# A change to a kernel

A Trainium2 kernel in Tile for eight cores. Each change is traced through the code before it is run; then its result is given, and at the end why.

## The reference

~~~python
import numpy as np
import jax
import jax.numpy as jnp
def _softmax(x, axis=-1):
    return jax.nn.softmax(x, axis=axis)
def _gelu(x):
    return jax.nn.gelu(x, approximate=True)
def _silu(x):
    return jax.nn.silu(x)
def _sigmoid(x):
    return jax.nn.sigmoid(x)
def _layernorm(x, axis=-1, eps=1e-5):
    m = jnp.mean(x, axis=axis, keepdims=True)
    v = jnp.var(x, axis=axis, keepdims=True)
    return (x - m) / jnp.sqrt(v + eps)
def _scatter_add(tgt, idx, src, axis=0):
    return tgt.at[idx].add(src)
def _segment_sum(src, seg, n):
    return jax.ops.segment_sum(src, seg, n)
kernel_name = 'mk_adj_resnorm_d2_adj_128_e95858'
def setup_float32(seed: int = 0):
    np.random.seed(seed)
    _w = jnp.asarray
    def _rec_inputs():
        import jax
        import jax.numpy as jnp
        _gk = jax.random.key(0)
        x = -0.000929 + 1 * jax.random.normal(jax.random.fold_in(_gk, 1), (3327, 128), jnp.float32)
        _w = (1.0 + jnp.arange(3327, dtype=jnp.float32)) ** -0.5
        _w = _w / _w.mean()
        _pij = jnp.clip(0.00480914 * _w[:, None] * _w[None, :], 0.0, 1.0)
        _a = jax.random.uniform(jax.random.fold_in(_gk, 2), (3327, 3327)) < _pij
        _a = jnp.logical_or(_a, jnp.eye(3327, dtype=bool))
        _af = _a.astype(jnp.float32)
        adj = _af
        return x, adj
    x, adj = _rec_inputs()
    def _L0_gnn_setup():
        import jax, jax.numpy as jnp
        import numpy as np
        N = 8192
        D = 128
        EDGE_P = 0.005
        key = jax.random.key(0)
        kx, ka, kb = jax.random.split(key, 3)
        x = jax.random.normal(kx, (N, D), dtype=jnp.float32)
        adj = (jax.random.uniform(ka, (N, N)) < EDGE_P).astype(jnp.float32)
        adj = jnp.maximum(adj, jnp.eye(N, dtype=jnp.float32))
        beta = jax.random.uniform(kb, (1,), dtype=jnp.float32)
        return {'x': x, 'adj': adj, 'beta': beta}
    _L0_gnn_all = _L0_gnn_setup()
    _L0_gnn_in = {k: v for k, v in _L0_gnn_all.items() if k in ('beta', )}
    del _L0_gnn_all
    def _L1_gnn_setup():
        import jax, jax.numpy as jnp
        import numpy as np
        N = 1024
        D = 128
        H = 8
        key = jax.random.key(0)
        ks = jax.random.split(key, 7)
        s = (D * H) ** (-0.5)
        return {'x': jax.random.normal(ks[0], (N, D), dtype=jnp.float32), 'spatial_encoding': jax.random.normal(ks[1], (N, N), dtype=jnp.float32), 'edge_encoding': jax.random.normal(ks[2], (N, N), dtype=jnp.float32), 'Wq': jax.random.normal(ks[3], (D * H, D), dtype=jnp.float32) * s, 'Wk': jax.random.normal(ks[4], (D * H, D), dtype=jnp.float32) * s, 'Wv': jax.random.normal(ks[5], (D * H, D), dtype=jnp.float32) * s, 'Wo': jax.random.normal(ks[6], (D, D * H), dtype=jnp.float32) * s}
    _L1_gnn_all = _L1_gnn_setup()
    _L1_gnn_in = {k: v for k, v in _L1_gnn_all.items() if k in ('Wq', 'Wk', 'Wv', 'Wo', )}
    del _L1_gnn_all
    return {
        "x": x,
        "adj": adj,
        "L0_gnn_beta": _L0_gnn_in["beta"],
        "L1_gnn_Wq": _L1_gnn_in["Wq"],
        "L1_gnn_Wk": _L1_gnn_in["Wk"],
        "L1_gnn_Wv": _L1_gnn_in["Wv"],
        "L1_gnn_Wo": _L1_gnn_in["Wo"],
    }
def reference_float32(x, adj, L0_gnn_beta, L1_gnn_Wq, L1_gnn_Wk, L1_gnn_Wv, L1_gnn_Wo):
    import jax
    import jax.numpy as jnp
    def _L0_gnn_ref(x, adj, beta):
        import jax, jax.numpy as jnp
        import numpy as np
        N = 8192
        D = 128
        EDGE_P = 0.005
        norm2 = jnp.linalg.norm(x, axis=1, keepdims=True)
        cos = beta[0] * (x @ x.T) / (norm2 @ norm2.T + 1e-07)
        masked = cos + (1.0 - adj) * -1000000000.0
        P = jax.nn.softmax(masked, axis=1)
        return P @ x
    def _L1_gnn_ref(x, spatial_encoding, edge_encoding, Wq, Wk, Wv, Wo):
        import jax, jax.numpy as jnp
        import numpy as np
        N = 1024
        D = 128
        H = 8
        n, d = x.shape
        h = Wq.shape[0] // d
        scale = d ** (-0.5)
        q = (x @ Wq.T).reshape(d, n, h)
        k = (x @ Wk.T).reshape(d, n, h)
        v = (x @ Wv.T).reshape(d, n, h)
        a = jnp.einsum('dnh,dmh->dnm', q, k) * scale
        a = a + spatial_encoding + edge_encoding
        a = jax.nn.softmax(a, axis=2)
        out = jnp.einsum('dnm,dmh->dnh', a, v)
        out = out.reshape(n, h * d)
        return out @ Wo.T
    x = _layernorm(x + _L0_gnn_ref(x, adj, L0_gnn_beta), axis=-1)
    x = _layernorm(x + _L1_gnn_ref(x, adj, adj, L1_gnn_Wq, L1_gnn_Wk, L1_gnn_Wv, L1_gnn_Wo), axis=-1)
    return x
def setup_inputs():
    return {k: jnp.asarray(v).astype(jnp.bfloat16) for k, v in setup_float32(0).items()}
def reference(**inputs):
    out = reference_float32(**{k: v.astype(jnp.float32) for k, v in inputs.items()})
    return jax.tree.map(lambda v: v.astype(jnp.bfloat16), out)
~~~

## The kernel

This version passes the check below. Lines that stand in the diff are not repeated here, as marked.

~~~python
import concourse.bass as bass
import concourse.tile as tile
from concourse import mybir
from concourse.masks import make_identity
from concourse.kernels.custom_comms.mesh import tile_mesh_allgather_device
N = 3327
NP = 3328
D = 128
H = 8
NT = 26
NBK = 8
BW = 416
HG = 4
# ... lines 14 to 37 stand in the diff
    wq, wk, wv, wo = ins["L1_gnn_Wq"], ins["L1_gnn_Wk"], ins["L1_gnn_Wv"], ins["L1_gnn_Wo"]
    out = outs[0]
    pid = nc.partition_id()
    r416 = pid * 416
    row_first = (r416 + 3326) % 3327
# ... lines 43 to 67 stand in the diff
            eng.dma_start(out=dst[1:104], in_=src[bass.ds(r416, 103), :])
        elif t < 3:
            eng.dma_start(out=dst[0:104], in_=src[bass.ds(r416 + (104 * t - 1), 104), :])
# ... lines 71 to 374 stand in the diff
        i0, nr = RT[t]
        p0 = 1 if t == 0 else 0
        g0 = i0 + p0 - 1
        eng = nc.sync if t % 2 == 0 else nc.scalar
# ... lines 379 to 383 stand in the diff
~~~

## The check

Each version is built for the chip and then run in the instruction-level simulator with its race detector on. The run must end, and the outputs must be finite and agree with the reference within bounds. A version can fail by a data race, a semaphore race, a deadlock, NaN or inf, wrong values, a read of memory that it has not written, or a refusal by the build. The simulator fills memory that was never written with NaN and refuses most reads of bytes that still belong to an earlier tile. Tile gives a tile its slot at its first write; tiles of one tag take their slots in the order in which the code first writes them, while other ready work may be reordered; a deadlock over slots is found when the kernel is built.

## Change 1, to the kernel above

~~~diff
--- before.py
+++ after.py
@@ -14,24 +14,17 @@
 GL = 417 * 128
 PAD = 144
 OTL = PAD + 53376
+CH = 416
 GROUPS = [list(range(8))]
 BF = mybir.dt.bfloat16
 F32 = mybir.dt.float32
 ACTF = mybir.ActivationFunctionType
 ALU = mybir.AluOpType
 AX = mybir.AxisListType
+PSUM = bass.MemoryType.PSUM
 RT = [(0, 104), (104, 104), (208, 104), (312, 105)]
 def input_shard_spec():
     return {}
-def layernorm(nc, pool, h, nr, out, mhalf):
-    st = pool.tile([128, 6], F32, name="ln_st")
-    mv = pool.tile([128, 2], F32, name="ln_mv")
-    rs = pool.tile([128, 1], F32, name="ln_rs")
-    nc.vector.bn_stats(out=st[:nr], in_=h)
-    nc.vector.bn_aggr(out=mv[:nr], in_=st[:nr])
-    nc.gpsimd.tensor_scalar(out=rs[:nr], in0=mv[:nr, 1:2], scalar1=1e-5, scalar2=None, op0=ALU.add)
-    nc.gpsimd.tensor_tensor(out=rs[:nr], in0=rs[:nr], in1=mhalf[:nr], op=ALU.pow)
-    nc.vector.tensor_scalar(out=out, in0=h, scalar1=mv[:nr, 0:1], scalar2=rs[:nr], op0=ALU.subtract, op1=ALU.mult)
 def kernel(tc, ins, outs):
     nc = tc.nc
     x, adj, beta = ins["x"], ins["adj"], ins["L0_gnn_beta"]
@@ -43,25 +36,38 @@
     row_last = (r416 + 415) % 3327
     off = 128 - pid * 16
     qkv_d = [nc.dram_tensor(n, [H, GL], BF) for n in ("q_scr", "k_scr", "v_scr")]
-    ot_d = nc.dram_tensor("o_scr", [H, OTL], BF)
+    ot_d = nc.dram_tensor("o_scr", [H + 1, OTL], F32)
     e_d = nc.dram_tensor("e_scr", [NBK, 128, NT * BW], BF)
-    persist = tc.alloc_tile_pool(name="persist", bufs=1)
+    pools = []
+    def mkpool(name, bufs, **kw):
+        p = tc.alloc_tile_pool(name=name, bufs=bufs, **kw)
+        pools.append(p)
+        return p
+    persist = mkpool("persist", 1)
+    lw = mkpool("lw", 1)
+    epool = mkpool("epool", 2)
+    qk = mkpool("qk", 2)
+    ps_s = mkpool("ps_s", 2, space=PSUM)
+    ps_v = mkpool("ps_v", 1, space=PSUM)
+    pro = tc.alloc_tile_pool(name="pro", bufs=1)
     ident = persist.tile([128, 128], BF, name="ident")
     make_identity(nc, ident[:])
-    sel = persist.tile([128, 4, 32], F32, name="sel")
-    nc.gpsimd.memset(sel[:], 0.0)
-    nc.gpsimd.affine_select(out=sel[:], in_=sel[:], compare_op=ALU.not_equal, fill=1.0, base=-8,
-                            pattern=[[-32, 4], [0, 32]], channel_multiplier=1)
     x1 = persist.tile([128, 4, D], F32, name="x1")
     woT = persist.tile([128, H, D], BF, name="woT")
     fin = persist.tile([128, 4, D], BF, name="fin")
-    zpad = persist.tile([8, PAD], BF, name="zpad")
-    nc.gpsimd.memset(zpad[:], 0.0)
-    nc.gpsimd.dma_start(out=ot_d[:, 0:PAD], in_=zpad[:])
-    nc.gpsimd.dma_start(out=ot_d[:, PAD + 16 * N:OTL], in_=zpad[:])
-    nc.gpsimd.memset(fin[:], 0.0)
     mhalf = persist.tile([128, 1], F32, name="mhalf")
-    nc.gpsimd.memset(mhalf[:], -0.5)
+    eps_l0 = persist.tile([128, 1], F32, name="eps_l0")
+    x_nat = persist.tile([128, NT, D], BF, name="x_nat")
+    xT = persist.tile([128, NP], BF, name="xT")
+    nb = persist.tile([128, NP], F32, name="nb")
+    xl = persist.tile([128, 4, D], BF, name="xl")
+    xlT = persist.tile([128, 4, 128], BF, name="xlT")
+    nl = persist.tile([128, 4], F32, name="nl")
+    beta_bc = persist.tile([128, 1], F32, name="beta_bc")
+    wT = [persist.tile([128, H, 128], BF, name=f"wT{i}") for i in range(3)]
+    bnext = persist.tile([128, D], F32, name="bnext")
+    bsend = persist.tile([128, D], F32, name="bsend")
+    bevery = persist.tile([128, 8, D], F32, name="bevery")
     def load_rows(dst, src, t, eng):
         if t == 0:
             eng.dma_start(out=dst[0:1], in_=src[bass.ds(row_first, 1), :])
@@ -71,304 +77,363 @@
         else:
             eng.dma_start(out=dst[0:104], in_=src[bass.ds(r416 + 311, 104), :])
             eng.dma_start(out=dst[104:105], in_=src[bass.ds(row_last, 1), :])
-    with tc.tile_pool(name="l0", bufs=1) as l0, tc.tile_pool(name="l0w", bufs=2) as l0w, \
-            tc.psum_pool(name="l0ps", bufs=2) as ps, tc.psum_pool(name="l0pt", bufs=2) as pt:
-        x_nat = l0.tile([128, NT, D], BF, name="x_nat")
-        nc.vector.memset(x_nat[:, NT - 1, :], 0.0)
-        nc.sync.dma_start(out=x_nat[:, 0:25, :], in_=x[0:3200, :].rearrange("(t p) c -> p t c", p=128))
-        nc.sync.dma_start(out=x_nat[0:127, 25, :], in_=x[3200:3327, :])
-        xl = l0.tile([128, 4, D], BF, name="xl")
-        nc.vector.memset(xl[:], 0.0)
-        for t in range(4):
-            load_rows(xl[:, t, :], x, t, nc.sync)
-        beta_sb = l0.tile([1, 1], BF, name="beta_sb")
-        nc.sync.dma_start(out=beta_sb[:], in_=beta[:].unsqueeze(0))
-        adjl = []
-        for t in range(4):
-            a = l0.tile([128, N], BF, name=f"adjl{t}")
-            load_rows(a, adj, t, nc.sync if t % 2 == 0 else nc.gpsimd)
-            adjl.append(a)
-        wn = []
-        for i, w in enumerate((wq, wk, wv)):
-            wt = l0.tile([128, 8, D], BF, name=f"w_nat{i}")
-            nc.gpsimd.dma_start(out=wt[:], in_=w[:, :].rearrange("(b p) c -> p b c", p=128))
-            wn.append(wt)
-        wo_nat = l0.tile([128, 1024], BF, name="wo_nat")
-        nc.gpsimd.dma_start(out=wo_nat[:], in_=wo[:, :])
-        ones_bf = l0.tile([128, 128], BF, name="ones_bf")
-        nc.vector.memset(ones_bf[:], 1.0)
-        xT = l0.tile([128, NP], BF, name="xT")
-        xsq = l0.tile([128, NP], BF, name="xsq")
+    def layernorm(h, nr, o):
+        st = lw.tile([128, 6], F32, name="ln_st")
+        mv = lw.tile([128, 2], F32, name="ln_mv")
+        rs = lw.tile([128, 1], F32, name="ln_rs")
+        nc.vector.bn_stats(out=st[:nr], in_=h)
+        nc.vector.bn_aggr(out=mv[:nr], in_=st[:nr])
+        nc.gpsimd.tensor_scalar(out=rs[:nr], in0=mv[:nr, 1:2], scalar1=1e-5, scalar2=None, op0=ALU.add)
+        nc.gpsimd.tensor_tensor(out=rs[:nr], in0=rs[:nr], in1=mhalf[:nr], op=ALU.pow)
+        nc.vector.tensor_scalar(out=o, in0=h, scalar1=mv[:nr, 0:1], scalar2=rs[:nr], op0=ALU.subtract, op1=ALU.mult)
+    def big(name):
+        return lw.tile([128, NP], BF, name=name, tag="big", bufs=4)
+    nc.vector.memset(x_nat[:, NT - 1, :], 0.0)
+    nc.vector.memset(xl[:], 0.0)
+    nc.sync.dma_start(out=x_nat[:, 0:13, :], in_=x[0:1664, :].rearrange("(t p) c -> p t c", p=128))
+    nc.scalar.dma_start(out=x_nat[:, 13:25, :], in_=x[1664:3200, :].rearrange("(t p) c -> p t c", p=128))
+    nc.sync.dma_start(out=x_nat[0:127, 25, :], in_=x[3200:3327, :])
+    load_rows(xl[:, 0, :], x, 0, nc.sync)
+    adj_l0 = big("adj_l0")
+    load_rows(adj_l0[:, 0:N], adj, 0, nc.scalar)
+    beta_sb = pro.tile([1, 1], BF, name="beta_sb")
+    nc.sync.dma_start(out=beta_sb[:], in_=beta[:].unsqueeze(0))
+    for t in range(1, 4):
+        load_rows(xl[:, t, :], x, t, nc.sync)
+    wn = []
+    for i, w in enumerate((wq, wk, wv)):
+        wt = pro.tile([128, 8, D], BF, name=f"w_nat{i}")
+        nc.sync.dma_start(out=wt[:], in_=w[:, :].rearrange("(b p) c -> p b c", p=128))
+        wn.append(wt)
+    wo_nat = pro.tile([128, 1024], BF, name="wo_nat")
+    nc.sync.dma_start(out=wo_nat[:], in_=wo[:, :])
+    nc.gpsimd.memset(mhalf[:], -0.5)
+    nc.gpsimd.memset(eps_l0[:], 1e-7)
+    nc.gpsimd.memset(fin[:], 0.0)
+    nc.gpsimd.memset(bnext[:], 0.0)
+    nc.gpsimd.memset(bsend[:], 0.0)
+    zpad = pro.tile([H + 1, PAD], F32, name="zpad")
+    nc.gpsimd.memset(zpad[:], 1.0)
+    nc.gpsimd.memset(zpad[0:H], 0.0)
+    nc.gpsimd.dma_start(out=ot_d[:, 0:PAD], in_=zpad[:])
+    nc.gpsimd.dma_start(out=ot_d[:, PAD + 16 * N:OTL], in_=zpad[:])
+    ones_bf = pro.tile([128, 128], BF, name="ones_bf")
+    nc.vector.memset(ones_bf[:], 1.0)
+    def stile(shape, dt):
+        return ps_s.tile(shape, dt, name="s", tag="s")
+    xsq = pro.tile([128, NP], BF, name="xsq")
+    for t0 in range(0, NT, 8):
+        n = min(8, NT - t0)
+        p = stile([128, 8, 128], BF)
+        for k in range(n):
+            nc.tensor.transpose(p[:, k, :], x_nat[:, t0 + k, :], ident[:])
+        src = p[:, 0:n, :].rearrange("p a b -> p (a b)")
+        nc.vector.tensor_copy(out=xT[:, t0 * 128:(t0 + n) * 128], in_=src)
+        nc.vector.tensor_mul(out=xsq[:, t0 * 128:(t0 + n) * 128], in0=xT[:, t0 * 128:(t0 + n) * 128],
+                             in1=xT[:, t0 * 128:(t0 + n) * 128])
+    nl2 = pro.tile([128, 4], F32, name="nl2")
+    sqj = pro.tile([128, 128], F32, name="sqj")
+    for t in range(4):
+        nc.scalar.activation(out=sqj[:], in_=xl[:, t, :], func=ACTF.Square, accum_out=nl2[:, t:t + 1])
+    nc.scalar.activation(out=nl[:], in_=nl2[:], func=ACTF.Sqrt)
+    for c0 in range(0, NP, 1536):
+        w = min(1536, NP - c0)
+        p = stile([128, 3, 512], F32)
+        for k in range(0, w, 512):
+            ww = min(512, w - k)
+            nc.tensor.matmul(p[:, k // 512, 0:ww], ones_bf[:], xsq[:, c0 + k:c0 + k + ww], start=True, stop=True)
+        nc.scalar.activation(out=nb[:, c0:c0 + w], in_=p[:].rearrange("p a b -> p (a b)")[:, 0:w], func=ACTF.Sqrt)
+    p = ps_v.tile([128, 4, 128], BF, name="misc", tag="misc")
+    for t in range(4):
+        nc.tensor.transpose(p[:, t, :], xl[:, t, :], ident[:])
+    nc.vector.tensor_copy(out=xlT[:], in_=p[:])
+    pb = ps_v.tile([128, 1], F32, name="misc", tag="misc")
+    nc.tensor.matmul(pb[:], ones_bf[0:1, :], beta_sb[:], start=True, stop=True)
+    nc.vector.tensor_copy(out=beta_bc[:], in_=pb[:])
+    def l0_mask(cs, adjt, nr, c0, w):
+        md = lw.tile([128, CH], F32, name="madd", bufs=2)
+        nc.gpsimd.tensor_scalar(out=md[:nr, 0:w], in0=adjt[:nr, c0:c0 + w], scalar1=1e9, scalar2=-1e9,
+                                op0=ALU.mult, op1=ALU.add)
+        nc.vector.scalar_tensor_tensor(out=cs[:nr, c0:c0 + w], in0=cs[:nr, c0:c0 + w], scalar=beta_bc[:nr],
+                                       in1=md[:nr, 0:w], op0=ALU.mult, op1=ALU.add)
+    def l0_softmax(st):
+        nr = st["nr"]
+        mx = lw.tile([128, 1], F32, name="mx")
+        nc.vector.tensor_reduce(out=mx[:nr], in_=st["mxs"][:nr], op=ALU.max, axis=AX.X, negate=True)
+        pr = big("pr")
+        nc.gpsimd.memset(pr[:, N:NP], 0.0)
+        sm = lw.tile([128, 1], F32, name="sm")
+        nc.scalar.activation(out=pr[:nr, 0:N], in_=st["cs"][:nr, 0:N], func=ACTF.Exp, bias=mx[:nr], scale=1.0,
+                             accum_out=sm[:nr])
+        st["pr"], st["sm"] = pr, sm
+        st["prT"] = lw.tile([128, NT, 106], BF, name="prT")
+    def l0_tr(st, t0, mk):
+        nr, n = st["nr"], min(8, NT - t0)
+        p = mk([128, 8, 128], BF)
+        for k in range(n):
+            nc.tensor.transpose(p[:, k, :nr], st["pr"][:nr, (t0 + k) * 128:(t0 + k + 1) * 128], ident[:nr, :nr])
+        nc.vector.tensor_copy(out=st["prT"][:, t0:t0 + n, :nr], in_=p[:, 0:n, :nr])
+    def l0_pv(st, t, mk):
+        nr = st["nr"]
+        po = mk([128, 128], F32)
+        for k in range(NT):
+            nc.tensor.matmul(po[:nr], st["prT"][:, k, :nr], x_nat[:, k, :], start=(k == 0), stop=(k == NT - 1))
+        rv = lw.tile([128, 1], F32, name="rv")
+        nc.vector.reciprocal(out=rv[:nr], in_=st["sm"][:nr])
+        hh = lw.tile([128, D], F32, name="hh")
+        nc.vector.scalar_tensor_tensor(out=hh[:nr], in0=po[:nr], scalar=rv[:nr], in1=xl[:nr, t, :],
+                                       op0=ALU.mult, op1=ALU.add)
+        layernorm(hh[:nr], nr, x1[:nr, t, :])
+        x1b = lw.tile([128, D], BF, name="x1b")
+        nc.vector.tensor_copy(out=x1b[:nr], in_=x1[:nr, t, :])
+        st["x1b"] = x1b
+    def l0_x1t(st, mk):
+        nr = st["nr"]
+        p = mk([128, 128], BF)
+        nc.tensor.transpose(p[:, :nr], st["x1b"][:nr], ident[:nr, :nr])
+        st["x1T"] = lw.tile([128, 128], BF, name="x1T")
+        nc.vector.tensor_copy(out=st["x1T"][:, :nr], in_=p[:, :nr])
+    def l0_qkv(st, t, i, k, mk, use_act):
+        nr, i0 = st["nr"], RT[t][0]
+        p = mk([128, 512], F32)
+        nc.tensor.matmul(p[:nr], st["x1T"][:, :nr], wT[i][:].rearrange("c h m -> c (h m)")[:, k * 512:(k + 1) * 512],
+                         start=True, stop=True)
+        qs = lw.tile([128, 4, 128], BF, name="qs", bufs=4)
+        o = qs[:nr].rearrange("p h m -> p (h m)")
+        if use_act:
+            nc.scalar.copy(out=o, in_=p[:nr])
+        else:
+            nc.vector.tensor_copy(out=o, in_=p[:nr])
+        nc.sync.dma_start(out=qkv_d[i][4 * k:4 * k + 4, i0 * 128:(i0 + nr) * 128].rearrange("h (i m) -> i h m", m=128),
+                          in_=qs[:nr])
+    def e_part(e, a, nr, s0, skip, t0, mk):
+        n = min(8, NT - t0)
+        p = mk([128, 8, 128], BF)
+        full = n if t0 + n < NT else n - 1
+        for k in range(n):
+            m0 = (t0 + k) * 128
+            mr = min(128, N - m0)
+            nc.tensor.transpose(p[:mr, k, :nr], a[:nr, m0:m0 + mr], ident[:nr, :nr])
+        w = nr - skip
+        nc.scalar.activation(out=e[:, t0:t0 + full, s0:s0 + w], in_=p[:, 0:full, skip:nr], func=ACTF.Exp, scale=2.0)
+        if full < n:
+            nc.scalar.activation(out=e[:127, NT - 1, s0:s0 + w], in_=p[:127, n - 1, skip:nr], func=ACTF.Exp, scale=2.0)
+    st0 = {"nr": RT[0][1]}
+    cs0 = lw.tile([128, NP], F32, name="cs")
+    st0["cs"] = cs0
+    st0["mxs"] = lw.tile([128, 8], F32, name="mxs")
+    nr = st0["nr"]
+    nc.scalar.activation(out=cs0[:nr, 0:N], in_=nb[:nr, 0:N], func=ACTF.Ln, scale=nl[:nr, 0:1], bias=eps_l0[:nr])
+    nc.scalar.activation(out=cs0[:nr, 0:N], in_=cs0[:nr, 0:N], func=ACTF.Exp, scale=-1.0)
+    for ci, c0 in enumerate(range(0, N, 3 * CH)):
+        w3 = min(3 * CH, N - c0)
+        p = stile([128, 3, 512], F32)
+        for k in range(0, w3, CH):
+            ww = min(CH, w3 - k)
+            nc.tensor.matmul(p[:nr, k // CH, 0:ww], xlT[:, 0, :nr], xT[:, c0 + k:c0 + k + ww], start=True, stop=True)
+        for k in range(0, w3, CH):
+            ww = min(CH, w3 - k)
+            c = c0 + k
+            nc.vector.tensor_mul(out=cs0[:nr, c:c + ww], in0=p[:nr, k // CH, 0:ww], in1=cs0[:nr, c:c + ww])
+            l0_mask(cs0, adj_l0, nr, c, ww)
+            nc.vector.tensor_reduce(out=st0["mxs"][:nr, c // CH:c // CH + 1], in_=cs0[:nr, c:c + ww], op=ALU.max, axis=AX.X)
+    l0_softmax(st0)
+    for t0 in range(0, NT, 8):
+        l0_tr(st0, t0, stile)
+    for i in range(3):
+        p = stile([128, 8, 128], BF)
+        for b in range(8):
+            nc.tensor.transpose(p[:, b, :], wn[i][:, b, :], ident[:])
+        nc.vector.tensor_copy(out=wT[i][:].rearrange("c h m -> c m h"), in_=p[:].rearrange("c b (q h) -> c (b q) h", h=H))
+    p = stile([128, 8, 128], BF)
+    for h in range(H):
+        nc.tensor.transpose(p[:, h, :], wo_nat[:].rearrange("o (m h) -> o h m", h=H)[:, h, :], ident[:])
+    nc.vector.tensor_copy(out=woT[:], in_=p[:])
+    l0_pv(st0, 0, stile)
+    l0_x1t(st0, stile)
+    for k in range(2):
+        for i in range(3):
+            l0_qkv(st0, 0, i, k, stile, i != 1)
+    e_own = epool.tile([128, NT, BW], BF, name="E")
+    nc.gpsimd.memset(e_own[:, NT - 1, :], 1.0)
+    for s in range(4):
+        nr = RT[s][1]
+        if s == 0:
+            a = adj_l0
+        else:
+            a = big("adj_own")
+            load_rows(a[:, 0:N], adj, s, nc.scalar)
         for t0 in range(0, NT, 8):
-            n = min(8, NT - t0)
-            p = pt.tile([128, 8, 128], BF, name="tr")
-            for k in range(n):
-                nc.tensor.transpose(p[:, k, :], x_nat[:, t0 + k, :], ident[:])
-            src = p[:, 0:n, :].rearrange("p a b -> p (a b)")
-            nc.vector.tensor_copy(out=xT[:, t0 * 128:(t0 + n) * 128], in_=src)
-            nc.scalar.activation(out=xsq[:, t0 * 128:(t0 + n) * 128], in_=src, func=ACTF.Square)
-        xlT = l0.tile([128, 4, 128], BF, name="xlT")
-        p = pt.tile([128, 8, 128], BF, name="tr")
-        for t in range(4):
-            nc.tensor.transpose(p[:, t, :], xl[:, t, :], ident[:])
-        nc.vector.tensor_copy(out=xlT[:], in_=p[:, 0:4, :])
-        nb = l0.tile([128, NP], F32, name="nb")
-        for c0 in range(0, NP, 1024):
-            w = min(1024, NP - c0)
-            p = ps.tile([128, 2, 512], F32, name="s")
-            for k in range(0, w, 512):
-                ww = min(512, w - k)
-                nc.tensor.matmul(p[:, k // 512, 0:ww], ones_bf[:], xsq[:, c0 + k:c0 + k + ww], start=True, stop=True)
-            nc.scalar.activation(out=nb[:, c0:c0 + w], in_=p[:].rearrange("p a b -> p (a b)")[:, 0:w], func=ACTF.Sqrt)
-        nl2 = l0.tile([128, 4], F32, name="nl2")
-        nl = l0.tile([128, 4], F32, name="nl")
-        sq_junk = l0.tile([128, 128], F32, name="sq_junk")
-        for t in range(4):
-            nc.scalar.activation(out=sq_junk[:], in_=xl[:, t, :], func=ACTF.Square, accum_out=nl2[:, t:t + 1])
-        nc.scalar.activation(out=nl[:], in_=nl2[:], func=ACTF.Sqrt)
-        pb = ps.tile([128, 2, 512], F32, name="s")
-        nc.tensor.matmul(pb[:, 0, 0:1], ones_bf[0:1, :], beta_sb[:], start=True, stop=True)
-        beta_bc = l0.tile([128, 1], F32, name="beta_bc")
-        nc.vector.tensor_copy(out=beta_bc[:], in_=pb[:, 0, 0:1])
-        wT = []
-        for i in range(3):
-            p = pt.tile([128, 8, 128], BF, name="tr")
-            for b in range(8):
-                nc.tensor.transpose(p[:, b, :], wn[i][:, b, :], ident[:])
-            wt = l0.tile([128, H, 128], BF, name=f"wT{i}")
-            nc.vector.tensor_copy(out=wt[:].rearrange("c h m -> c m h"),
-                                  in_=p[:].rearrange("c b (q h) -> c (b q) h", h=H))
-            wT.append(wt)
-        p = pt.tile([128, 8, 128], BF, name="tr")
-        for h in range(H):
-            nc.tensor.transpose(p[:, h, :], wo_nat[:].rearrange("o (m h) -> o h m", h=H)[:, h, :], ident[:])
-        nc.vector.tensor_copy(out=woT[:], in_=p[:])
-        x1T = l0.tile([128, 4, 128], BF, name="x1T")
-        for t in range(4):
-            nr = RT[t][1]
-            den = l0w.tile([128, N], F32, name="den")
-            nc.vector.tensor_scalar(out=den[:nr], in0=nb[:nr, 0:N], scalar1=nl[:nr, t:t + 1], scalar2=1e-7,
-                                    op0=ALU.mult, op1=ALU.add)
-            nc.vector.reciprocal(out=den[:nr], in_=den[:nr])
-            madd = l0w.tile([128, N], F32, name="madd")
-            nc.scalar.activation(out=madd[:nr], in_=adjl[t][:nr], func=ACTF.Copy, scale=1e9, bias=-1e9)
-            cs = l0w.tile([128, N], F32, name="cs")
-            for c0 in range(0, N, 1024):
-                w = min(1024, N - c0)
-                p = ps.tile([128, 2, 512], F32, name="s")
-                for k in range(0, w, 512):
-                    ww = min(512, w - k)
-                    nc.tensor.matmul(p[:nr, k // 512, 0:ww], xlT[:, t, :nr], xT[:, c0 + k:c0 + k + ww], start=True, stop=True)
-                nc.vector.tensor_tensor(out=cs[:nr, c0:c0 + w], in0=p[:nr].rearrange("p a b -> p (a b)")[:, 0:w],
-                                        in1=den[:nr, c0:c0 + w], op=ALU.mult)
-            nc.vector.scalar_tensor_tensor(out=cs[:nr], in0=cs[:nr], scalar=beta_bc[:nr], in1=madd[:nr],
-                                           op0=ALU.mult, op1=ALU.add)
-            mx = l0w.tile([128, 1], F32, name="mx")
-            nc.vector.tensor_reduce(out=mx[:nr], in_=cs[:nr], op=ALU.max, axis=AX.X, negate=True)
-            pr = l0w.tile([128, NP], BF, name="pr")
-            nc.gpsimd.memset(pr[:, N:NP], 0.0)
-            sm = l0w.tile([128, 1], F32, name="sm")
-            nc.scalar.activation(out=pr[:nr, 0:N], in_=cs[:nr], func=ACTF.Exp, bias=mx[:nr], scale=1.0, accum_out=sm[:nr])
-            prT = l0w.tile([128, NT, 106], BF, name="prT")
-            for t0 in range(0, NT, 8):
-                n = min(8, NT - t0)
-                p = pt.tile([128, 8, 128], BF, name="tr")
-                for k in range(n):
-                    nc.tensor.transpose(p[:, k, :nr], pr[:nr, (t0 + k) * 128:(t0 + k + 1) * 128], ident[:nr, :nr])
-                nc.vector.tensor_copy(out=prT[:, t0:t0 + n, :nr], in_=p[:, 0:n, :nr])
-            po = pt.tile([128, 128], F32, name="po", bufs=1)
-            for k in range(NT):
-                nc.tensor.matmul(po[:nr], prT[:, k, :nr], x_nat[:, k, :], start=(k == 0), stop=(k == NT - 1))
-            rv = l0w.tile([128, 1], F32, name="rv")
-            nc.vector.reciprocal(out=rv[:nr], in_=sm[:nr])
-            hh = l0w.tile([128, D], F32, name="hh")
-            nc.vector.scalar_tensor_tensor(out=hh[:nr], in0=po[:nr], scalar=rv[:nr], in1=xl[:nr, t, :],
-                                           op0=ALU.mult, op1=ALU.add)
-            layernorm(nc, l0w, hh[:nr], nr, x1[:nr, t, :], mhalf)
-            x1b = l0w.tile([128, D], BF, name="x1b")
-            nc.vector.tensor_copy(out=x1b[:nr], in_=x1[:nr, t, :])
-            p = pt.tile([128, 8, 128], BF, name="tr")
-            nc.tensor.transpose(p[:, 0, :nr], x1b[:nr], ident[:nr, :nr])
-            nc.vector.tensor_copy(out=x1T[:, t, :nr], in_=p[:, 0, :nr])
-            for i in range(3):
-                p = ps.tile([128, 2, 512], F32, name="s")
-                for k in range(2):
-                    nc.tensor.matmul(p[:nr, k, :], x1T[:, t, :nr],
-                                     wT[i][:].rearrange("c h m -> c (h m)")[:, k * 512:(k + 1) * 512], start=True, stop=True)
-                qs = l0w.tile([128, H, 128], BF, name="qs", bufs=4)
-                if i == 1:
-                    nc.vector.tensor_copy(out=qs[:nr].rearrange("p h m -> p (h m)"), in_=p[:nr].rearrange("p a b -> p (a b)"))
-                else:
-                    nc.scalar.copy(out=qs[:nr].rearrange("p h m -> p (h m)"), in_=p[:nr].rearrange("p a b -> p (a b)"))
-                i0 = RT[t][0]
-                nc.sync.dma_start(out=qkv_d[i][:, i0 * 128:(i0 + nr) * 128].rearrange("h (i m) -> i h m", m=128), in_=qs[:nr])
-    main = tc.alloc_tile_pool(name="main", bufs=1)
-    epool = tc.alloc_tile_pool(name="epool", bufs=2)
-    work = tc.alloc_tile_pool(name="work", bufs=4)
-    small = tc.alloc_tile_pool(name="small", bufs=2)
-    ps_s = tc.alloc_tile_pool(name="ps_s", bufs=2, space=bass.MemoryType.PSUM)
-    ps_v = tc.alloc_tile_pool(name="ps_v", bufs=1, space=bass.MemoryType.PSUM)
-    qT = main.tile([128, HG, NP], BF, name="qT")
-    kT = main.tile([128, HG, NP], BF, name="kT")
-    vA = main.tile([128, HG, NT, 128], BF, name="vA")
-    nc.gpsimd.memset(qT[:], 0.0)
-    nc.gpsimd.memset(kT[:], 1.0)
-    for hg in range(HG):
-        for j in range(4):
-            d = hg * 4 + j
-            nc.sync.dma_start(out=qT[32 * j:32 * j + 8, hg, 0:N], in_=qkv_d[0][:, bass.ds(off + d * N, N)])
-            nc.sync.dma_start(out=kT[32 * j:32 * j + 8, hg, 0:N], in_=qkv_d[1][:, bass.ds(off + d * N, N)])
-    def build_v(hg):
-        vT = small.tile([128, NP], BF, name="vT", bufs=1)
-        nc.gpsimd.memset(vT[:], 1.0)
+            e_part(e_own, a, nr, max(104 * s - 1, 0), 1 if s == 0 else 0, t0, stile)
+    tile_mesh_allgather_device(tc, e_d[:, :, :], e_own[:].rearrange("p a b -> p (a b)"), "R p f -> S R p f",
+                               replica_groups=GROUPS)
+    e_cur = epool.tile([128, NT, BW], BF, name="E")
+    nc.gpsimd.memset(e_cur[:, NT - 1, :], 1.0)
+    for s in range(4):
+        a = big("adj_b0")
+        nc.sync.dma_start(out=a[0:104, 0:N], in_=adj[104 * s:104 * s + 104, :])
+        for t0 in range(0, NT, 8):
+            e_part(e_cur, a, 104, 104 * s, 0, t0, stile)
+    pro.release()
+    work = mkpool("work", 5, reuse_waits="tile")
+    small = mkpool("small", 1, reuse_waits="tile")
+    def misc(shape, dt):
+        return ps_v.tile(shape, dt, name="misc", tag="misc")
+    def load_qk(hg):
+        qT = qk.tile([128, NP], BF, name="qT")
+        kT = qk.tile([128, NP], BF, name="kT")
+        vT = big("vT")
+        nc.gpsimd.memset(qT[:], 0.0)
+        nc.gpsimd.memset(kT[:], 1.0)
+        nc.gpsimd.memset(vT[:, 0:N], 1.0)
         nc.gpsimd.memset(vT[:, N:NP], 0.0)
         for j in range(4):
             d = hg * 4 + j
-            nc.gpsimd.dma_start(out=vT[32 * j:32 * j + 8, 0:N], in_=qkv_d[2][:, bass.ds(off + d * N, N)])
-        for t0 in range(0, NT, 8):
-            n = min(8, NT - t0)
-            p = ps_v.tile([128, 8, 128], BF, name="misc")
-            for k in range(n):
-                nc.tensor.transpose(p[:, k, :], vT[:, (t0 + k) * 128:(t0 + k + 1) * 128], ident[:])
-            nc.vector.tensor_copy(out=vA[:, hg, t0:t0 + n, :], in_=p[:, 0:n, :])
-    def load_adj_block(b):
-        tiles = []
-        for s in range(4):
-            a = work.tile([104, N], BF, name="adjb", bufs=4)
-            n0 = b * BW + s * 104
-            nr = min(104, N - n0)
-            nc.sync.dma_start(out=a[:nr], in_=adj[n0:n0 + nr, :])
-            tiles.append((a, nr))
-        return tiles
-    def build_e_start(b):
-        e = epool.tile([128, NT, BW], BF, name="E")
-        nc.gpsimd.memset(e[:, NT - 1, :], 1.0)
-        if b == NBK - 1:
-            nc.gpsimd.memset(e[:, :, BW - 1:BW], 1.0)
-        return e, load_adj_block(b)
-    def build_e_part(e, tiles, t0):
-        p = ps_v.tile([128, 2, 512], BF, name="misc")
-        nw = sum(nr for _, nr in tiles)
-        mr = 128
-        for k in range(2):
-            m0 = (t0 + k) * 128
-            mr = min(128, N - m0)
-            for s, (a, nr) in enumerate(tiles):
-                nc.tensor.transpose(p[:mr, k, s * 104:s * 104 + nr], a[:nr, m0:m0 + mr], ident[:nr, :nr])
-        if mr == 128:
-            nc.scalar.activation(out=e[:, t0:t0 + 2, 0:nw], in_=p[:, :, 0:nw], func=ACTF.Exp, scale=2.0)
-        else:
-            nc.scalar.activation(out=e[:, t0, 0:nw], in_=p[:, 0, 0:nw], func=ACTF.Exp, scale=2.0)
-            nc.scalar.activation(out=e[:mr, t0 + 1, 0:nw], in_=p[:mr, 1, 0:nw], func=ACTF.Exp, scale=2.0)
-    bsend = main.tile([128, D], F32, name="bsend")
-    nc.gpsimd.memset(bsend[:], 0.0)
-    bevery = main.tile([128, 8, D], F32, name="bevery")
-    bnext = main.tile([128, D], F32, name="bnext")
-    nc.gpsimd.memset(bnext[:], 0.0)
+            for i, tl in enumerate((qT, kT, vT)):
+                eng = nc.sync if (i + j) % 2 == 0 else nc.gpsimd
+                eng.dma_start(out=tl[32 * j:32 * j + 8, 0:N], in_=qkv_d[i][:, bass.ds(off + d * N, N)])
+        vA = qk.tile([128, NT, 4, 16], BF, name="vA")
+        return {"qT": qT, "kT": kT, "vT": vT, "vA": vA}
+    def build_v(h, t0, mk):
+        n = min(8, NT - t0)
+        p = mk([128, 8, 128], BF)
+        for k in range(n):
+            nc.tensor.transpose(p[:, k, :], h["vT"][:, (t0 + k) * 128:(t0 + k + 1) * 128], ident[:])
+        nc.vector.tensor_copy(out=h["vA"][:, t0:t0 + n],
+                              in_=p[:, 0:n, :].rearrange("p a (j c) -> p a j c", c=32)[:, :, :, 0:16])
     def finish_rows(t):
         i0, nr = RT[t]
-        orow = small.tile([128, H, 128], BF, name="orow", bufs=1)
+        orow = small.tile([128, H + 1, 128], F32, name="orow")
         nc.sync.dma_start(out=orow[:nr],
                           in_=ot_d[:, bass.ds(PAD - off + i0 * 128, nr * 128)].rearrange("h (i m) -> i h m", m=128))
-        p = ps_v.tile([128, 8, 128], BF, name="misc")
+        rec = small.tile([128, 128], F32, name="rec")
+        nc.vector.reciprocal(out=rec[:nr], in_=orow[:nr, H, :])
+        on = small.tile([128, H, 128], BF, name="on")
+        nc.vector.tensor_mul(out=on[:nr], in0=orow[:nr, 0:H, :], in1=rec[:nr].unsqueeze(1).to_broadcast([nr, H, 128]))
+        p = misc([128, 8, 128], BF)
         for h in range(H):
-            nc.tensor.transpose(p[:, h, :nr], orow[:nr, h, :], ident[:nr, :nr])
-        oT = small.tile([128, H, 128], BF, name="oT", bufs=1)
+            nc.tensor.transpose(p[:, h, :nr], on[:nr, h, :], ident[:nr, :nr])
+        oT = small.tile([128, H, 128], BF, name="oT")
         nc.vector.tensor_copy(out=oT[:, :, :nr], in_=p[:, :, :nr])
-        py = ps_v.tile([128, 512], F32, name="misc")
+        py = misc([128, D], F32)
         for h in range(H):
-            nc.tensor.matmul(py[:nr, 0:D], oT[:, h, :nr], woT[:, h, :], start=(h == 0), stop=(h == H - 1))
+            nc.tensor.matmul(py[:nr], oT[:, h, :nr], woT[:, h, :], start=(h == 0), stop=(h == H - 1))
         hh = small.tile([128, D], F32, name="hh2")
         if t == 0:
-            nc.vector.tensor_copy(out=bsend[0:1, :], in_=py[0:1, 0:D])
-        nc.vector.tensor_add(out=hh[:nr], in0=py[:nr, 0:D], in1=x1[:nr, t, :])
+            nc.vector.tensor_copy(out=bsend[0:1, :], in_=py[0:1])
+        nc.vector.tensor_add(out=hh[:nr], in0=py[:nr], in1=x1[:nr, t, :])
         if t == 3:
             nc.vector.tensor_add(out=hh[:nr], in0=hh[:nr], in1=bnext[:nr])
-        layernorm(nc, small, hh[:nr], nr, fin[:nr, t, :], mhalf)
+        layernorm(hh[:nr], nr, fin[:nr, t, :])
         if t == 0:
             tile_mesh_allgather_device(tc, bevery[:], bsend[:], "R p f -> S p R f", replica_groups=GROUPS)
             nc.gpsimd.dma_start(out=bnext[104:105, :], in_=bevery[0:1, bass.ds((pid + 1) % 8, 1), :])
     scale = float(D) ** -0.5
-    build_v(0)
-    e0, adj0 = build_e_start(0)
-    for t0 in range(0, NT, 2):
-        build_e_part(e0, adj0, t0)
-    nc.sync.dma_start(out=e_d[0], in_=e0[:].rearrange("p a b -> p (a b)"))
+    def l0_tasks(t):
+        st = {"nr": RT[t][1]}
+        nr = st["nr"]
+        def begin():
+            st["cs"] = lw.tile([128, NP], F32, name="cs")
+            st["mxs"] = lw.tile([128, 8], F32, name="mxs")
+            st["adj"] = big("adj_bg")
+            load_rows(st["adj"][:, 0:N], adj, t, nc.sync)
+        def chunk(c):
+            c0, w = c * CH, min(CH, N - c * CH)
+            cs = st["cs"]
+            nc.vector.tensor_scalar(out=cs[:nr, c0:c0 + w], in0=nb[:nr, c0:c0 + w], scalar1=nl[:nr, t:t + 1],
+                                    scalar2=1e-7, op0=ALU.mult, op1=ALU.add)
+            for q0 in range(0, w, 104):
+                qw = min(104, w - q0)
+                nc.vector.reciprocal(out=cs[:nr, c0 + q0:c0 + q0 + qw], in_=cs[:nr, c0 + q0:c0 + q0 + qw])
+            p = misc([128, CH], F32)
+            nc.tensor.matmul(p[:nr, 0:w], xlT[:, t, :nr], xT[:, c0:c0 + w], start=True, stop=True)
+            nc.vector.tensor_mul(out=cs[:nr, c0:c0 + w], in0=p[:nr, 0:w], in1=cs[:nr, c0:c0 + w])
+            l0_mask(cs, st["adj"], nr, c0, w)
+            nc.vector.tensor_reduce(out=st["mxs"][:nr, c:c + 1], in_=cs[:nr, c0:c0 + w], op=ALU.max, axis=AX.X)
+        tasks = [begin] + [lambda c=c: chunk(c) for c in range(8)]
+        tasks.append(lambda: l0_softmax(st))
+        tasks += [lambda t0=t0: l0_tr(st, t0, misc) for t0 in range(0, NT, 8)]
+        tasks.append(lambda: l0_pv(st, t, misc))
+        tasks.append(lambda: l0_x1t(st, misc))
+        tasks += [lambda i=i, k=k: l0_qkv(st, t, i, k, misc, False) for k in range(2) for i in range(3)]
+        return tasks
+    hd = load_qk(0)
+    for t0 in range(0, NT, 8):
+        build_v(hd, t0, stile)
+    heads = {0: hd}
+    gs = []
+    for t0 in range(0, 24, 3):
+        for j in range(4):
+            gs.append([(t0 + q, (j + q) % 4) for q in range(3)])
+    gs += [[(24, 0), (24, 1), (24, 2)], [(25, 0), (25, 1), (25, 2)], [(24, 3), (25, 3)]]
+    NG = len(gs)
+    flat = [p for g in gs for p in g]
+    first = {j: min(i for i, p in enumerate(flat) if p[1] == j) for j in range(4)}
+    final = {j: max(i for i, p in enumerate(flat) if p[1] == j) for j in range(4)}
     units = [(hg, b) for hg in range(HG) for b in range(NBK)]
-    e_cur = e0
     pend = []
     def emit_av(item):
-        hg, b, pr, pairs, av, last = item
+        hg, b, pr, pairs, av, base = item
+        vA = heads[hg]["vA"]
         for k, (t, j) in enumerate(pairs):
-            nc.tensor.matmul(av[32 * j:32 * j + 32, 0:BW], vA[:, hg, t, 32 * j:32 * j + 32], pr[:, k, :],
-                             start=(t == 0), stop=(t == NT - 1))
-        if last:
-            finish_unit(hg, b, av)
-    def finish_unit(hg, b, av):
-        osb = small.tile([128, BW], F32, name="osb")
-        nc.vector.tensor_copy(out=osb[:], in_=av[:, 0:BW])
-        pd = ps_v.tile([128, 512], F32, name="misc")
-        nc.tensor.matmul(pd[:, 0:BW], sel[:].rearrange("p a b -> p (a b)"), osb[:], start=True, stop=True)
-        rec = small.tile([128, BW], F32, name="rec")
-        nc.vector.reciprocal(out=rec[:], in_=pd[:, 0:BW])
-        on = small.tile([128, BW], BF, name="on")
-        nc.vector.tensor_mul(out=on[:], in0=osb[:], in1=rec[:])
-        nw = min(BW, N - b * BW)
-        for j in range(4):
-            c0 = PAD + (hg * 4 + j) * N + b * BW
-            nc.gpsimd.dma_start(out=ot_d[:, c0:c0 + nw], in_=on[32 * j:32 * j + 8, 0:nw])
+            nc.tensor.matmul(av[32 * j:32 * j + 16, 0:BW], vA[:, t, j, :], pr[:, k, :],
+                             start=(base + k == first[j]), stop=(base + k == final[j]))
+        if base + len(pairs) == len(flat):
+            osb = small.tile([128, BW], F32, name="osb", bufs=2)
+            nw = min(BW, N - b * BW)
+            nc.vector.tensor_copy(out=osb[0:112, :], in_=av[0:112, 0:BW])
+            for j in range(4):
+                c0 = PAD + (hg * 4 + j) * N + b * BW
+                (nc.sync if j % 2 else nc.gpsimd).dma_start(out=ot_d[:, c0:c0 + nw], in_=osb[32 * j:32 * j + 9, 0:nw])
     with tc.manual_schedule(engines={mybir.EngineType.PE}):
+        bg = []
+        gcount = 0
         for ui, (hg, b) in enumerate(units):
-            nxt = None
+            if b == 0 and hg + 1 < HG:
+                bg = l0_tasks(hg + 1)
+            e_next = None
             if ui + 1 < len(units):
-                nhg, nb_ = units[ui + 1]
-                if nhg == 0:
-                    nxt = build_e_start(nb_)
-                else:
-                    en = epool.tile([128, NT, BW], BF, name="E")
-                    nc.sync.dma_start(out=en[:].rearrange("p a b -> p (a b)"), in_=e_d[nb_])
-                    nxt = (en, None)
+                e_next = epool.tile([128, NT, BW], BF, name="E")
+                nc.sync.dma_start(out=e_next[:].rearrange("p a b -> p (a b)"), in_=e_d[units[ui + 1][1]])
             av = ps_v.tile([128, 512], F32, name="av")
-            allp = [(t, j) for t in range(NT) for j in range(4)]
-            gs = [allp[i:i + 3] for i in range(0, len(allp), 3)]
-            etodo = list(range(0, NT, 2)) if nxt is not None and nxt[1] is not None else []
+            h = heads[hg]
+            base = 0
             for gi, pairs in enumerate(gs):
                 n = len(pairs)
-                s = ps_s.tile([128, 3, 512], F32, name="s")
+                s = stile([128, 3, 512], F32)
                 for k, (t, j) in enumerate(pairs):
-                    nc.tensor.matmul(s[:, k, 0:BW], kT[32 * j:32 * j + 9, hg, t * 128:(t + 1) * 128],
-                                     qT[32 * j:32 * j + 9, hg, b * BW:(b + 1) * BW], start=True, stop=True)
-                pe = work.tile([128, 3, BW], BF, name="pe")
+                    nc.tensor.matmul(s[:, k, 0:BW], h["kT"][32 * j:32 * j + 9, t * 128:(t + 1) * 128],
+                                     h["qT"][32 * j:32 * j + 9, b * BW:(b + 1) * BW], start=True, stop=True)
+                pe = work.tile([128, 3, BW], BF, name="pe", bufs=3)
                 nc.scalar.activation(out=pe[:, 0:n, :], in_=s[:, 0:n, 0:BW], func=ACTF.Exp, scale=scale)
                 pm = work.tile([128, 3, BW], BF, name="pm")
-                k = 0
-                while k < n:
-                    t = pairs[k][0]
-                    k2 = k
-                    while k2 < n and pairs[k2][0] == t:
-                        k2 += 1
-                    nc.vector.tensor_mul(out=pm[:, k:k2, :], in0=pe[:, k:k2, :],
-                                         in1=e_cur[:, t, :].unsqueeze(1).to_broadcast([128, k2 - k, BW]))
-                    k = k2
-                pend.append((hg, b, pm, pairs, av, gi == len(gs) - 1))
-                if len(pend) > 2:
-                    emit_av(pend.pop(0))
-                if etodo and gi >= 6 and gi % 2 == 0:
-                    build_e_part(nxt[0], nxt[1], etodo.pop(0))
-                if gi == 12 and b == 2 and hg + 1 < HG:
-                    build_v(hg + 1)
+                ts = [t for t, _ in pairs]
+                if ts[0] == ts[-1]:
+                    ev = e_cur[:, ts[0], :].unsqueeze(1).to_broadcast([128, n, BW])
+                else:
+                    ev = e_cur[:, ts[0]:ts[0] + n, :]
+                nc.vector.tensor_mul(out=pm[:, 0:n, :], in0=pe[:, 0:n, :], in1=ev)
+                pend.append((hg, b, pm, pairs, av, base))
+                base += n
+                gcount += 1
+                if gcount % 2 == 0:
+                    while len(pend) > 2:
+                        emit_av(pend.pop(0))
+                if 1 <= b and gi % 7 == 3 and bg:
+                    bg.pop(0)()
+                if hg + 1 < HG and b == 7:
+                    assert not bg
+                    if gi == 0:
+                        heads[hg + 1] = load_qk(hg + 1)
+                    elif gi >= 18 and gi % 4 == 2 and gi < 34:
+                        build_v(heads[hg + 1], (gi - 18) // 4 * 8, misc)
                 if gi == 24 and b == 0 and hg > 0:
                     finish_rows(hg - 1)
-            while etodo:
-                build_e_part(nxt[0], nxt[1], etodo.pop(0))
-            if nxt is not None:
-                if nxt[1] is not None:
-                    nc.sync.dma_start(out=e_d[units[ui + 1][1]], in_=nxt[0][:].rearrange("p a b -> p (a b)"))
-                e_cur = nxt[0]
+            e_cur = e_next
         while pend:
             emit_av(pend.pop(0))
         finish_rows(3)
-    every = main.tile([128, 8, 4 * D], BF, name="every")
+    every = epool.tile([128, 8, 4 * D], BF, name="every", tag="E")
     tile_mesh_allgather_device(tc, every[:], fin[:].rearrange("p a b -> p (a b)"), "R p f -> S p R f", replica_groups=GROUPS)
     o7 = out[0:2912, :].rearrange("(r i) o -> i r o", i=416)
     for t in range(4):
@@ -379,5 +444,5 @@
         eng.dma_start(out=o7[g0:g0 + nr - p0], in_=every[p0:nr, 0:7, t * D:(t + 1) * D])
         nr7 = nr if t < 3 else 104
         eng.dma_start(out=out[2912 + g0:2912 + g0 + nr7 - p0, :], in_=every[p0:nr7, 7, t * D:(t + 1) * D])
-    for pool in (ps_v, ps_s, small, work, epool, main, persist):
+    for pool in reversed(pools):
         pool.release()
~~~

### Trace

1. The diff, hunk by hunk.
 - Header: adds `CH = 416` and `PSUM`, moves `layernorm` inside the kernel. `RT` is unchanged.
 - `ot_d` becomes `[H + 1, OTL]` F32, so a denominator row travels with the numerators. `zpad` follows.
 - Pools: `persist`, `lw`, `epool`, `qk`, `ps_s` (2 slots), `ps_v` (`misc`, `av`), then `pro`, released before `work` and `small`.
 - L0: row tile 0 is done up front; row tiles 1 to 3 become `l0_tasks`, run inside the main loop.
 - E blocks: each core builds its own, then gathers all into `e_d`; block 0 is also built locally.
 - `load_qk(hg)` loads one head group at a time from `qkv_d`.
 - The AV matmul writes 16 rows per j instead of 32; `osb` copies `av[0:112]`; `gs` is regrouped.
 - `finish_rows` divides by row H. `every` takes tag "E". Pools are released in reverse.

2. PSUM banks. `stile` is at most [128,3,512] F32, three banks, times 2 slots: 6. `misc` is at most 2048 bytes, one bank. `av` is one bank. The total is 8 of 8. A `[128, 8, 128]` BF tile is 2048 bytes and fits either tag.

3. SBUF after `pro.release()`, in bytes per partition, with small tiles padded to 32.
 - persist: 256+2048+2048+1024+32+32+6656+6656+13312+1024+1024+32+32+6144+512+512+4096 = 45440.
 - lw: big 26624, statistics 96, madd 3328, mx/sm/rv 96, prT 5536, hh 512, x1b 256, x1T 256, qs 4096, cs 13312, mxs 32 = 54144.
 - epool: 2 × 21632 = 43264. qk: 2 × (6656+6656+3328) = 33280.
 - work: 3 × 2496 + 5 × 2496 = 19968. small: 4608+512+2048+2048+512+3328 = 13056.
 - The sum is 209152. The Trainium skill's SBUF page gives about 208 KiB usable, so about 3,700 bytes remain. Any space taken by the gather helper is not printed.

4. L0 for row tile 0: is anything read before it is written? `xl` and tile 25 of `x_nat` are memset first. `adj_l0` is filled over 0:N and read only up to N. `mxs` columns: c0 = 0, 1248, 2496, with c // CH = 0..7, and the last width is 415, so all eight are written. `pr[:, N:NP]` is memset. `prT` is written for all 26 k. L0 holds.

5. Own E block: do the offsets tile 416 columns? s=0: s0=0, skip 1, width 103. s=1: 103 to 207. s=2: 207 to 311. s=3: nr=105, 311 to 416. At t0=24, n=2 and full=1; tile 25 gets `e[:127, NT - 1, ...]` over a memset of 1.0, so row 127 is 1.0 and meets a zero in `vT[:, N:NP]`. For core 7 the last column is row 0's, and `nw` = 415 drops it. Closed.

6. `load_qk(0)`: are all the columns it reads written by then? The writer is `qkv_d[i][4 * k:4 * k + 4, i0 * 128:(i0 + nr) * 128]`. Before the main loop it runs only for t=0, where `RT[0] = (0, 104)`, so columns 0 to 13311 are written, on all eight heads (k=0,1) and all three tensors.
 The reader is `qkv_d[i][:, bass.ds(off + d * N, N)]` with d = hg*4 + j. For hg=0, j=3 it covers off + 9981 to off + 13307.
 `off = 128 - pid * 16`: core 0 has 128, so the last column is 13435; core 7 has 16, so the last is 13323. Both exceed 13311. Core 0 reads 124 unwritten columns and core 7 reads 12.

7. Could the write of those columns still come first? Columns 13312 to 13439 belong to local row 104, the first row of `RT[1] = (104, 104)`. They are stored by `l0_qkv(st, 1, ...)`, which is in `l0_tasks(1)`. That list is created at unit (0, 0), and popped only under `if 1 <= b and gi % 7 == 3 and bg`. `hd = load_qk(0)` is traced before the unit loop begins. A later write in program order is a write after read: Tile makes it wait for the load. So no schedule supplies the columns.

8. Does an initial fill cover them? `zpad` goes only to `ot_d`. The destination's memsets of `qT`, `kT` and `vT` are replaced by the DMA over 0:N. `qkv_d` is a plain scratch with no other writer in the printed lines. The left-out lines are unchanged context around `load_rows` and the output, not writers shown for `qkv_d`. The simulator's fill, NaN, is therefore what the load reads for `qT`, `kT` and `vT` in partitions 96..103.

9. Followed further, if the read itself is not refused: at t=25, j=3, `h["kT"][96:105, 3200:3328]` would hold NaN in columns from off-dependent 3203 on core 0. The scores, `pe`, `pm` and `av[96:112]` would then turn NaN. Through the contraction over m, every query of d=3 is affected, so this is no padding that gets dropped.

10. The same boundary for later groups. hg=1 needs up to off + 26616 and tiles 0 and 1 end at 26624: core 7 needs 26632, core 0 needs 26744. hg=2 needs off + 39924 against 39936, also short. hg=3 has everything. Three of four groups load early.

11. AV rows: who writes `av[16:32]`? The matmul writes `av[32 * j:32 * j + 16, 0:BW]`, rows 0–15, 32–47, 64–79 and 96–111. The copy is `nc.vector.tensor_copy(out=osb[0:112, :], in_=av[0:112, 0:BW])`, reading 16–31, 48–63 and 80–95 too. The `av` bank is used by that tag only, and the PSUM page says inactive partitions of a written quadrant keep their data untouched. Those bytes are never written either. The output DMAs take only `osb[32 * j:32 * j + 9]`, so the values are discarded, but the read itself is a second read of unwritten memory.

12. Remaining places. `ot_d`: the highest read is 144 - 16 + 53376 = 53504, below OTL 53520. Column groups: 8 × 4 groups of 3, then 3+3+2, total 104; `first` and `final` flags follow the emitted order, and each j sits in its own quadrant of the `av` bank. `big` order: `adj_l0`, `pr`, three own, four b0, `vT`; each older tile's last read precedes the need for its slot, so no cycle shows. `every` in an E slot is written by peers; the helper that orders this is not printed, so nothing is claimed.

13. Weighing. The `load_qk(0)` read of `qkv_d` beyond column 13311 happens on every core and every schedule, before the first unit. The unwritten `av` rows come later, at the first unit's end. Both are reads of unwritten memory; if the read itself is not refused, NaN follows in the scores. The forecast is a failure, named as a read of never-written memory, with NaN as the alternative name.

Verdict before the run: it reads memory that it has not written, or goes out of bounds (chance of passing: 3 in 100).

### Result

The version produced NaN or inf.

~~~text
concourse.bass_interp.WorkerFailure: Worker process crashed during simulation: 1 (exit code 1), 3 (exit code 1), 5 (exit code 1)
Worker 1 raised bass_rust.NonfiniteError: q_scr has 992 nan elements, 3.7270814547640514%
(The other workers' errors are in this exception's `raised`, and on stderr.)
~~~

## Trying a fix

Step 6: 992 is 8 heads × 124, core 0's shortfall, of 8 × 3327 elements; worker 1 likely is not core 1. Overlapping L0 tiles, 105 rows each, supply row 104(t+1) without moving finish or E tiles. Step 11's gap in `av` needs copying only written rows.

~~~diff
--- before.py
+++ after.py
@@ -72,7 +72,7 @@
         if t == 0:
             eng.dma_start(out=dst[0:1], in_=src[bass.ds(row_first, 1), :])
-            eng.dma_start(out=dst[1:104], in_=src[bass.ds(r416, 103), :])
+            eng.dma_start(out=dst[1:105], in_=src[bass.ds(r416, 104), :])
         elif t < 3:
-            eng.dma_start(out=dst[0:104], in_=src[bass.ds(r416 + (104 * t - 1), 104), :])
+            eng.dma_start(out=dst[0:105], in_=src[bass.ds(r416 + (104 * t - 1), 105), :])
         else:
             eng.dma_start(out=dst[0:104], in_=src[bass.ds(r416 + 311, 104), :])
@@ -219,5 +219,5 @@
         if full < n:
             nc.scalar.activation(out=e[:127, NT - 1, s0:s0 + w], in_=p[:127, n - 1, skip:nr], func=ACTF.Exp, scale=2.0)
-    st0 = {"nr": RT[0][1]}
+    st0 = {"nr": 105}
     cs0 = lw.tile([128, NP], F32, name="cs")
     st0["cs"] = cs0
@@ -331,5 +331,5 @@
     scale = float(D) ** -0.5
     def l0_tasks(t):
-        st = {"nr": RT[t][1]}
+        st = {"nr": 105}
         nr = st["nr"]
         def begin():
@@ -382,5 +382,6 @@
             osb = small.tile([128, BW], F32, name="osb", bufs=2)
             nw = min(BW, N - b * BW)
-            nc.vector.tensor_copy(out=osb[0:112, :], in_=av[0:112, 0:BW])
+            for j in range(4):
+                nc.vector.tensor_copy(out=osb[32 * j:32 * j + 9, :], in_=av[32 * j:32 * j + 9, 0:BW])
             for j in range(4):
                 c0 = PAD + (hg * 4 + j) * N + b * BW
~~~

Stores now end at columns 13440, 26752 and 40064 before the loads that need at most 13436, 26744 and 40052. `prT` has 106 columns, so 105 rows fit, and no tile grows. The boundary rows are stored twice, the later store waiting for the load. The `av` copies read only written rows. What remains is a fault hidden until now, such as a race around the gathers or in the rewritten schedule. Chance of passing: 77 in 100.

The patched version passed the check.

The pass confirms that the row-boundary read was the fault reported. The `av` hunk was not run alone, so its need is unproven, and the patched version was not run on a chip. The patch cures the fault and keeps the staged loading. It adds a little work: each boundary row is computed twice. The second store, which waits for the earlier load, could be dropped by storing from `qs[1:nr]` into columns that start at `(i0 + 1) * 128` for t > 0.

## Why change 1 failed

Scratch in DRAM holds only what has been stored. A load of it is safe only if every column that it reads was stored earlier in program order, since a store that comes later in the code is made to wait for the load. The rule that unwritten memory is NaN is the check's.

The first kernel ran all four row tiles before it loaded q and k, so a head group that ran past its row tile found the next row already there.

On a chip the run is harmed too: by the code, `qT`, `kT` and `vT` would take stale DRAM for real rows.

The trace in hindsight. The forecast of a failure was right, with NaN as its second name. Steps 6 and 7 decided it, and both hold: the read passes the last stored column, and its writer comes only after the load. The result settles step 13's doubt: the read surfaced as a NaN report on `q_scr`, not on the scores. Step 10's later groups were not reached in the failing run; the patched version extends their rows as well.

The second fault, step 11's unwritten `av` rows 16–31, 48–63 and 80–95, was not reached either, and no run shows what the check would say of it. The patched version copies only rows that the matmul writes. Step 3 left the gather helper's space open because its code is not printed; step 12 claimed nothing about its ordering.

To carry over. When a change loads scratch data in pieces before all its producers have run, compare the last column each piece reads, at the largest core offset, with the last column stored by then.
